# A change to a kernel

A Trainium2 kernel in raw Bass. Each change is traced through the code before it is run; then its result is given, and at the end why.

## The inputs

From the reference program:

~~~python
kernel_name = 'mk_cond_resid_d4_seqx_r4_a94a6c'
~~~

The reference program's inputs, by name, type and shape:

~~~text
x: float32 [4, 512, 256]
cond_8: float32 [4, 8]
L0_cond_skill_gate: float32 [8, 256, 1024]
L0_cond_skill_up: float32 [8, 256, 1024]
L0_cond_skill_down: float32 [8, 1024, 256]
L0_cond_shared_gate: float32 [256, 1024]
L0_cond_shared_up: float32 [256, 1024]
L0_cond_shared_down: float32 [1024, 256]
L1_cond_W_up: float32 [8, 512, 256]
L1_cond_b_up: float32 [8, 512]
L1_cond_W_gate: float32 [8, 512, 256]
L1_cond_b_gate: float32 [8, 512]
L1_cond_W_down: float32 [8, 256, 512]
L1_cond_b_down: float32 [8, 256]
L2_cond_weight: float32 [8, 256, 256]
L2_cond_mask: float32 [256, 256]
L2_cond_bias: float32 [256]
L3_cond_W_base: float32 [256, 256]
L3_cond_b_base: float32 [256]
L3_cond_As: float32 [8, 16, 256]
L3_cond_Bs: float32 [8, 256, 16]
~~~

## The kernel

This version passes the check below. Parts that the changes do not touch are left out, as marked.

~~~python
import numpy as np
import concourse.bass as bass
from concourse import mybir
from contextlib import ExitStack
F32 = mybir.dt.float32
F32R = mybir.dt.float32r
I32 = mybir.dt.int32
U32 = mybir.dt.uint32
ALU = mybir.AluOpType
ACT = mybir.ActivationFunctionType
AX = mybir.AxisListType
P = 128
B, S, D = 4, 512, 256
E = 8
I0 = 1024
H1 = 512
R = 16
KD = D // P
NQ = S // P
MLP_CHUNKS = I0 // P
CH = 3 * MLP_CHUNKS
C1 = H1 // P
# ... lines 23 to 25 left out
KIND = 2 * 3
SCALE = 1.0 / 12
# ... lines 28 to 34 stand in the diff
OUT_AT = 8
# ... lines 36 to 45 stand in the diff
    return 0 if first(b) else b * (CH + 2 * C1) - C1
def hiddens_before(b):
    return 0 if first(b) else b * (CH + C1) - C1
def splits_done(b, i):
    return b * (CH - 2) + i + 1
def tails_before(b):
    return b * 3 - 1 + len(PREPS) if not first(b) else len(PREPS)
# ... lines 53 to 65 left out
ORDER = {later: list(SCHED[later][0]) for later in SCHED}
def hidden_of(b, i):
# ... lines 68 to 79 stand in the diff
    return m - 3 if m >= 4 else m // 2 - 1
def raw_slot(p):
# ... lines 82 to 86 left out
def build(nc, t):
    ctx = ExitStack()
    with ctx:
        def sb(name, shape, dt=F32):
            return ctx.enter_context(nc.sbuf_tensor(name, shape, dt))
        def sem(name):
            return ctx.enter_context(nc.semaphore(name))
# ... lines 94 to 99 left out
        x_nat = early[:, :].rearrange("p (b q d) -> p b q d", b=B, q=NQ)
        w2_raw = early[:, :].rearrange("p (g k d) -> p g (k d)", g=E, k=KD)
        x_hi = sb("x_hi", [P, KD, B * S], F32R)
        x_lo = sb("x_lo", [P, KD, B * S], F32R)
        xs = sb("xs", [P, KD, S])
        xs_hi = sb("xs_hi", [P, KD, S], F32R)
        xs_lo = sb("xs_lo", [P, KD, S], F32R)
        hid = sb("hid", [P, 2, S])
        hid_hi = sb("hid_hi", [P, 2, S], F32R)
        hid_lo = sb("hid_lo", [P, 2, S], F32R)
        raw_up1 = sb("raw_up1", [P, C1, D])
        raw_gate1 = sb("raw_gate1", [P, C1, D])
        raw_down1 = sb("raw_down1", [P, KD, H1])
        w1_hi = sb("w1_hi", [P, C1, KIND, P], F32R)
        w1_lo = sb("w1_lo", [P, C1, KIND, P], F32R)
        a2 = sb("a2", [P, KD * D])
        a2_hi = sb("a2_hi", [P, KD * D], F32R)
        a2_lo = sb("a2_lo", [P, KD * D], F32R)
        c3 = sb("c3", [P, KD * D])
        c3_hi = sb("c3_hi", [P, KD * D], F32R)
        c3_lo = sb("c3_lo", [P, KD * D], F32R)
        ca_hi = sb("ca_hi", [P, KD * D], F32R)
        ca_lo = sb("ca_lo", [P, KD * D], F32R)
# ... lines 123 to 141 left out
        bias_all = sb("bias_all", [P, B, D])
        out_sb = sb("out_sb", [P, NQ, D])
        bias_diag = out_sb[0:B, :, :]
        ident = sb("ident", [P, P])
# ... lines 146 to 153 stand in the diff
        expo = sb("expo", [B, E])
        zsum = sb("zsum", [B, 1])
# ... lines 156 to 159 left out
        pick = sb("pick", [B, PICK])
        wsum = sb("wsum", [B, 1])
# ... lines 162 to 177 stand in the diff
        bank_b = [ctx.enter_context(nc.psum_tensor(f"bank_b{n}", [P, S], F32)) for n in range(2)]
        out0 = ctx.enter_context(nc.psum_tensor("out0", [P, KD, S], F32))
# ... lines 180 to 188 stand in the diff
        w1_in = sem("w1_in")
        rows_moved = sem("rows_moved")
        last_stored = sem("last_stored")
        const_pool = sem("const_pool")
# ... lines 193 to 197 left out
        split_hi = sem("split_hi")
        split_lo = sem("split_lo")
        a_ready = sem("a_ready")
        b_ready = sem("b_ready")
        act_ready = sem("act_ready")
        hid_ready = sem("hid_ready")
        hid_hi_ready = sem("hid_hi_ready")
        hid_lo_ready = sem("hid_lo_ready")
        down_done = sem("down_done")
        turn_lo = sem("turn_lo")
        turn_hi = sem("turn_hi")
        tail_ready = sem("tail_ready")
        tail_free = sem("tail_free")
        l3_hi = sem("l3_hi")
        x_hi_ready = sem("x_hi_ready")
        xsum_ready = sem("xsum_ready")
        xs_ready = sem("xs_ready")
        xs_hi_ready = sem("xs_hi_ready")
        xs_lo_ready = sem("xs_lo_ready")
        a2_step = sem("a2_step")
        weights_f = sem("weights_f")
        weights_hi = sem("weights_hi")
        weights_lo = sem("weights_lo")
        bias1_staged = sem("bias1_staged")
# ... lines 222 to 227 stand in the diff
                eng.wait_ge(semaphore, value)
        def batch_cols(b):
            return bass.ds(b * S, S)
        def split_slots(i):
            if i < 2:
                return res_hi[:, i], res_lo[:, i]
            s = (i - 2) % W_SLOTS
            return w_hi[:, s], w_lo[:, s]
        @block.sync
        def _(sp):
# ... lines 238 to 251 left out
            def expert_pieces(b, n):
                e = sp.value_load(chosen[0:1, bass.ds(b * 3 + n, 1)], min_val=0, max_val=E - 1)
                rows = [w[bass.ds(e, 1)].rearrange("a r c -> (a r) c") for w in skill]
                for p in range(4 * (n + 1), 4 * (n + 2)):
                    load_piece(p, splits_done(b, 2 * (p - RAW_SLOTS) + 1), *rows)
# ... lines 257 to 263 stand in the diff
                    sp.dma_start(raw[:, raw_slot(0), n:n + 2, cols],
                                 w.rearrange("(k p) i -> p k i", p=P)[:, :, cols]).then_inc(first_in[c], 16)
# ... lines 266 to 275 left out
            with sp.Fori(1, B) as b:
                for p in range(1, 4):
                    last = max(q for q in range(1, PIECES) if raw_slot(q) == raw_slot(p))
                    load_piece(p, splits_done(b - 1, 2 * last + 1), *shared)
# ... lines 280 to 286 stand in the diff
        @block.gpsimd
        def _(pool):
# ... lines 289 to 306 stand in the diff
                    .then_inc(turn_in, 16)
            pool.dma_start(a3, t["L3_cond_As"].rearrange("e r c -> (e r) c")).then_inc(l3_in, 16)
            row = lambda name: t[name].rearrange("(a n) -> a n", a=1)
            pool.dma_start(bias3_b[:, :], row("L3_cond_b_base").broadcast_to([B, D])).then_inc(rows_moved, 16)
            pool.dma_start(bias2_rows, row("L2_cond_bias").broadcast_to([P, D])).then_inc(l3_in, 16)
            pool.dma_start(bias2[:, :], t["L2_cond_bias"].rearrange("(k p) -> p k", p=P),
                           allow_slow_non_contiguous=True).then_inc(l3_in, 16)
# ... lines 314 to 319 left out
            def load_l1(b):
                e = pool.value_load(chosen[0:1, bass.ds(b * 3 + 2, 1)], min_val=0, max_val=E - 1)
                row = lambda name: t["L1_cond_" + name][bass.ds(e, 1)].rearrange("a r c -> (a r) c")
# ... lines 323 to 328 stand in the diff
                               out_sb[:, :, :]).then_inc(rows_moved, 16)
            pool.wait_ge(chosen_ready, 1)
            pool.wait_ge(tail_free, len(PREPS))
            load_l1(0)
            with pool.Fori(1, B) as b:
# ... lines 334 to 339 stand in the diff
        def _(act):
            def split(b, i):
                p = i // 2
                if i < 2:
                    act.wait_ge(first_in[i], 48)
                else:
                    act.wait_ge(raw_in[raw_slot(p)], 64 * raw_uses(b, p))
                if i >= 2:
                    if i - W_SLOTS >= 2:
                        wait(act, down_done, hiddens_before(b) + hidden_of(b, i - W_SLOTS) + 1)
                    elif not first(b):
                        last = max(c for c in range(CH) if c >= 2 and (c - i) % W_SLOTS == 0)
                        act.wait_ge(down_done, hiddens_before(b) - CH + last + 1)
                nc.scalar.activation(split_slots(i)[0], raw[:, raw_slot(p), :, (i % 2) * P:(i % 2 + 1) * P],
                                     ACT.Copy).then_inc(split_hi, 1)
            def activate(b, n, pair, func, bias=None):
# ... lines 356 to 358 left out
                nc.scalar.activation(hid[:, n % 2], bank_a[pair % 2][:, :], func, **kw).then_inc(act_ready, 1)
            def hidden_hi(b, n):
                act.wait_ge(hid_ready, hiddens_before(b) + n + 1)
                wait(act, down_done, hiddens_before(b) + n - 1)
# ... lines 363 to 370 stand in the diff
                    act.wait_ge(l3_in, 48)
                    nc.scalar.activation(a3_hi[:, :], a3, ACT.Copy).then_inc(l3_hi, 1)
                    act.wait_ge(tail_free, PREPS.index(("turn",)) + 1)
                    nc.scalar.activation(b3_y_hi[:, :], b3_y, ACT.Copy).then_inc(l3_hi, 1)
# ... lines 375 to 380 left out
            def l1_chunks(b, n0, pair0):
                for c in range(C1):
                    if c == 0:
                        act.wait_ge(bias1_staged, b)
                    activate(b, n0 + c, pair0 + c, ACT.Silu, bias1[:, c:c + 1])
                    hidden_hi(b, n0 + c)
# ... lines 387 to 398 stand in the diff
                    act.wait_ge(hid_lo_ready, hiddens_before(B) + last_of_slot(m))
                    nc.scalar.activation(hid[slot], bank_a[m % 2][:, 0:HALF], ACT.Silu,
                                         bias=bias1[:, m % C1:m % C1 + 1]).then_inc(act_ready, 1)
# ... lines 402 to 409 stand in the diff
                    activate(b, n, pair, ACT.Gelu_apprx_tanh)
                    if i + SPLIT_AHEAD < CH:
                        split(b, i + SPLIT_AHEAD)
                    hidden_hi(b, n)
                    if first(b) and i in PREP_AT:
                        prep_hi(PREP_AT[i])
# ... lines 416 to 421 stand in the diff
                            residual_hi(b, 1)
                    if i == C_AT:
# ... lines 424 to 445 stand in the diff
                dve.wait_ge(split_hi, splits_done(b, i))
                hi, lo = split_slots(i)
                nc.vector.tensor_tensor(lo, raw[:, raw_slot(i // 2), :, (i % 2) * P:(i % 2 + 1) * P],
                                        hi.bitcast(F32), ALU.subtract).then_inc(split_lo, 1)
            def hidden(b, n, pair, weight=None, bias=None):
                dve.wait_ge(act_ready, hiddens_before(b) + n + 1)
                dve.wait_ge(b_ready, pairs_before(b) + pair + 1)
                tile, bank = hid[:, n % 2], bank_b[pair % 2][:, :]
                if bias is not None:
                    ins = nc.vector.scalar_tensor_tensor(tile, bank, bias, tile, ALU.add, ALU.mult)
# ... lines 456 to 472 left out
            def l1_chunks(b, n0, pair0):
                for c in range(C1):
                    if c == 0:
                        dve.wait_ge(bias1_staged, b)
# ... lines 477 to 484 stand in the diff
            def a2_steps(b, i):
# ... lines 486 to 491 left out
                elif n < E:
                    ins = nc.vector.scalar_tensor_tensor(a2[:, :], w2_raw[:, n, :], mine[:, 5 + n:6 + n], a2[:, :],
                                                         ALU.mult, ALU.add)
                elif n == E:
                    ins = nc.vector.tensor_tensor(a2[:, :], a2[:, :], mask_nat[:, :], ALU.mult)
                else:
                    for k in range(KD):
                        block_k = a2[:, k * D + k * P:k * D + (k + 1) * P]
                        ins = nc.vector.tensor_tensor(block_k, block_k, ident[:, :], ALU.add)
# ... lines 501 to 503 left out
            def c3_sum(b):
                dve.wait_ge(tail_ready, tails_before(b) + product_of(b, "c"))
# ... lines 506 to 548 stand in the diff
                    dve.wait_ge(b_ready, pairs_before(B) + m + 1)
                    nc.vector.scalar_tensor_tensor(hid[slot], bank_b[m % 2][:, 0:HALF], bias1[:, C1 + c:C1 + c + 1],
                                                   hid[slot], ALU.add, ALU.mult).then_inc(hid_ready, 1)
# ... lines 552 to 575 stand in the diff
                ins.then_inc(prep_step, 1)
                dve.wait_ge(prep_step, steps[0])
            def prep(what):
# ... lines 579 to 581 left out
                if what[0] == "x":
                    for k in range(KD):
                        cols = batch_cols(what[1])
                        dve.wait_ge(x_hi_ready, 2 * what[1] + k + 1)
                        ins = nc.vector.tensor_tensor(x_lo[:, k, cols], tail[:, k, :], x_hi[:, k, cols].bitcast(F32),
                                                      ALU.subtract)
                elif what[0] == "route":
                    sums = tail[:, 0, 0:B * PICK]
                    nc.vector.tensor_copy(chosen[0:1, :].rearrange("p (b n) -> p b n", n=3),
                                          sums[0:1, :].rearrange("p (b n) -> p b n", n=PICK)[:, :, 2:5])\
# ... lines 592 to 603 stand in the diff
                        block_k = base_t[:, k, k * P:(k + 1) * P]
                        nc.vector.tensor_tensor(block_k, block_k, ident[:, :], ALU.add)
# ... lines 606 to 627 left out
            def step(ins):
                route_steps[0] += 1
                ins.then_inc(route_step, 1)
                dve.wait_ge(route_step, route_steps[0])
# ... lines 632 to 636 left out
            def route_shares():
# ... lines 638 to 646 left out
                nc.vector.tensor_copy(pick[:, 2:4], arg_p[:, 0:2])
                nc.vector.tensor_copy(pick[:, 4:5], arg_l[:, 0:1])
# ... lines 649 to 660 stand in the diff
                    if i == MLP_CHUNKS:
# ... lines 662 to 669 left out
                    if with_tail:
                        if i == 0:
# ... lines 672 to 677 stand in the diff
                            x2(b, hidden_of(b, L1_AFTER) + C1)
                        if i == OUT_AT:
# ... lines 680 to 692 stand in the diff
                        x_sum(b)
# ... lines 694 to 708 stand in the diff
            def product(out, w_hi_, w_lo_, v_hi, v_lo, start, stop):
                nc.tensor.matmul(out, w_hi_, v_hi, start=start, stop=False)
                nc.tensor.matmul(out, w_hi_, v_lo, start=False, stop=False)
                return nc.tensor.matmul(out, w_lo_, v_hi, start=False, stop=stop)
            def gate_up(b, pair, weights, v_hi, v_lo):
                hi, lo = weights
# ... lines 715 to 719 left out
            def down(b, n, weights, banks, start, stop):
# ... lines 721 to 726 left out
                for j in range(KD):
                    ins = nc.tensor.matmul(banks[:, j, :], hi[:, 4 + j], hid_lo[:, n % 2], start=False, stop=stop)
                ins.then_inc(down_done, 1)
# ... lines 730 to 736 stand in the diff
                        ins = nc.tensor.transpose(bank_a[pair % 2][:, (2 * n + k) * P:(2 * n + k + 1) * P],
                                                  w[:, c, k * P:(k + 1) * P], ident[:, :])
                ins.then_inc(a_ready, 1)
# ... lines 740 to 743 left out
            def wait_pair_free(b, pair):
                if pair >= 2:
                    what, i = ORDER[not first(b)][pair - 2]
                    if what == "turn":
                        pe.wait_ge(turn_lo, C1 * b + i + 1)
                    else:
# ... lines 750 to 760 stand in the diff
                if i == 0 and not first(b):
                    pe.wait_ge(xs_ready, 4 * (b - 1) + 2)
# ... lines 763 to 768 stand in the diff
                    pe.wait_ge(xs_lo_ready, 4 * (b - 1) + 2)
# ... lines 770 to 793 left out
            def x4_tiles(tiles, bank_of):
                for q in tiles:
                    rows = slice(q * P, (q + 1) * P)
                    for k in range(KD):
# ... lines 798 to 817 stand in the diff
                                          xs_hi[:, k, cols], xs_lo[:, k, cols], k == 0, k == KD - 1)
                        ins.then_inc(done, 1)
                def down_half(m):
                    h, c = m // C1, m % C1
                    cols, slot = slice(h * HALF, (h + 1) * HALF), half_slot(m)
                    pe.wait_ge(hid_lo_ready, hiddens_before(B) + m + 1)
# ... lines 824 to 870 stand in the diff
                                            ident[:, :])
# ... lines 872 to 884 left out
            def batch(b, with_tail):
                for i in range(CH):
# ... lines 887 to 909 left out
                    if i == C_AT:
# ... lines 911 to 926 stand in the diff
          "L1_cond_b_gate", "L1_cond_W_down", "L1_cond_b_down", "L2_cond_weight", "L2_cond_mask", "L2_cond_bias",
# ... lines 928 to 943 left out
~~~

## The check

Each version is built for the chip and then run in the instruction-level simulator with its race detector on. The run must end, and the outputs must be finite and agree with the reference within bounds. A version can fail by a data race, a semaphore race, a deadlock, NaN or inf, wrong values, a read of memory that it has not written, or a refusal by the build. The simulator fills memory that was never written with NaN and refuses most reads of bytes that still belong to an earlier tile.

## Change 1, to the kernel above

~~~diff
--- before.py
+++ after.py
@@ -28,7 +28,7 @@
 LORA_SCALE = 32.0 / R
 PICK = 5 + E
 HALF = S // 2
-PREP_AT = {1: ("route",), 2: ("x", 1), 3: ("x", 2), 4: ("x", 3), 5: ("cols",), 6: ("turn",), 8: ("bias",), 9: ("rows",)}
+PREP_AT = {1: ("route",), 2: ("x", 1), 3: ("x", 2), 4: ("x", 3), 5: ("turn",), 8: ("bias",), 9: ("rows",)}
 PREPS = [("x", 0)] + [PREP_AT[i] for i in sorted(PREP_AT)]
 L1_AFTER = 5
 X2_AT = L1_AFTER + 1
@@ -36,10 +36,12 @@
 C_AT = 11
 A_FROM = 9
 A_SPLIT_AT = A_FROM + E + 2
-CA_AT = A_SPLIT_AT + 1
+CA_AT = CH - 1
+CA_SPLIT_AT = 1
 XSUM_AT = 22
 TURN_AT = 17
 SPLIT_AHEAD = 2
+WARM = (7, 6)
 def first(b):
     return isinstance(b, int) and b == 0
 def pairs_before(b):
@@ -68,12 +70,10 @@
     return SCHED[not first(b)][1]["L0", i]
 def pair_of(b, what, i):
     return SCHED[not first(b)][0][what, i]
-ROUTE_STEPS = 15
+ROUTE_STEPS = 13
 A_STEPS = E + 3
 def product_of(b, what):
     return ("out", "c", "ca").index(what) + 1 - first(b)
-def part_of(m, halves):
-    return (slice(None), slice(None), slice(m * HALF, (m + 1) * HALF)) if halves else (slice(None), m)
 def half_slot(m):
     return slice(None), (m % 4) // 2, slice((m % 2) * HALF, (m % 2 + 1) * HALF)
 def last_of_slot(m):
@@ -146,8 +146,6 @@
         ones = sb("ones", [B, P])
         expand = sb("expand", [E, P])
         logits = sb("logits", [B, E])
-        iota_i = sb("iota_i", [B, E], I32)
-        iota_f = sb("iota_f", [B, E])
         top_l = sb("top_l", [B, 8])
         arg_l = sb("arg_l", [B, 8], U32)
         neg_max = sb("neg_max", [B, 1])
@@ -162,16 +160,13 @@
         wrec = sb("wrec", [B, 1])
         wnorm = sb("wnorm", [B, 2])
         wpart = sb("wpart", [B, 2])
-        warm = hid[:, 0, :]
-        onehot = sb("onehot", [B, E])
+        warm = hid[:, 0, 0:P]
         pick_diag = sb("pick_diag", [B, B, PICK])
         picks = sb("picks", [P, B, PICK])
         chosen = sb("chosen", [1, B * 3], I32)
-        cond_oh_t = sb("cond_oh_t", [E, 2, B])
+        cond_t = sb("cond_t", [E, B])
         y_lora = sb("y_lora", [P, B])
-        bias1_nat = raw_up1[0:E, :, :].rearrange("e c d -> e (c d)")
-        bias1_down = sb("bias1_down", [E, D])
-        bias1_all = sb("bias1_all", [P, B, 2 * C1 + KD])
+        bias1_raw = sb("bias1_raw", [P, 2 * C1 + KD])
         bias1 = sb("bias1", [P, 2 * C1 + KD])
         mine = sb("mine", [P, PICK])
         bank_a = [ctx.enter_context(nc.psum_tensor(f"bank_a{n}", [P, S], F32)) for n in range(2)]
@@ -180,9 +175,9 @@
         tail = ctx.enter_context(nc.psum_tensor("tail", [P, KD, S], F32))
         raw_in = [sem(f"raw_in{s}") for s in range(RAW_SLOTS)]
         first_in = [sem(f"first_in{c}") for c in range(2)]
-        x_in = [sem(f"x_in{b}") for b in range(B)]
+        x0_in = [sem(f"x0_in{k}") for k in range(KD)]
+        x_in = [None] + [sem(f"x_in{b}") for b in range(1, B)]
         cond_in = sem("cond_in")
-        bias1_in = sem("bias1_in")
         w2_in = sem("w2_in")
         turn_in = sem("turn_in")
         l3_in = sem("l3_in")
@@ -222,6 +217,12 @@
         mine_staged = sem("mine_staged")
         out_ready = sem("out_ready")
         warm_ready = sem("warm_ready")
+        x0_turned = sem("x0_turned")
+        bank0_done = sem("bank0_done")
+        end_hi = sem("end_hi")
+        end_f = sem("end_f")
+        end_lo = sem("end_lo")
+        end_rows = sem("end_rows")
         block = ctx.enter_context(nc.Block())
         def wait(eng, semaphore, value):
             if not (isinstance(value, int) and value <= 0):
@@ -257,7 +258,7 @@
             x_rows = t["x"].rearrange("b (p q) d -> b p q d", q=NQ)
             for k in range(KD):
                 cols = slice(k * P, (k + 1) * P)
-                sp.dma_start(x_nat[:, 0, :, cols], x_rows[0][:, :, cols]).then_inc(x_in[0], 16)
+                sp.dma_start(x_nat[:, 0, :, cols], x_rows[0][:, :, cols]).then_inc(x0_in[k], 16)
             for c in range(2):
                 cols = slice(c * P, (c + 1) * P)
                 for n, w in ((0, shared[0]), (2, shared[1])):
@@ -280,7 +281,7 @@
                 expert_pieces(b, 0)
                 expert_pieces(b, 1)
             for h in range(2):
-                sp.wait_ge(out_ready, 2 * (B - 1) + h + 1)
+                sp.wait_ge(out_ready, 2 * (B - 1) + 1 + 2 * h)
                 sp.dma_start(t["out"][B - 1].rearrange("(p q) d -> p q d", q=NQ)[:, 2 * h:2 * h + 2],
                              out_sb[:, 2 * h:2 * h + 2, :]).then_inc(last_stored, 16)
             sp.wait_ge(last_stored, 32)
@@ -289,18 +290,14 @@
             pool.dma_start(logits[:, :], t["cond_8"]).then_inc(cond_in, 16)
             nc.gpsimd.memset(ident[:, :], 0.0).then_inc(const_pool, 1)
             nc.gpsimd.memset(expand[:, :], 1.0).then_inc(const_pool, 1)
-            nc.gpsimd.iota(iota_i[:, :], pattern=[[1, E]], base=0, channel_multiplier=0).then_inc(const_pool, 1)
-            pool.wait_ge(const_pool, 3)
+            pool.wait_ge(const_pool, 2)
             nc.gpsimd.affine_select(out=ident[:, :], in_=ident[:, :], compare_op=ALU.not_equal, fill=1.0, base=0,
                                     pattern=[[-1, P]], channel_multiplier=1).then_inc(const_pool, 1)
             nc.gpsimd.affine_select(out=expand[:, :], in_=expand[:, :], compare_op=ALU.is_ge, fill=0.0, base=0,
                                     pattern=[[1, P]], channel_multiplier=-R).then_inc(const_pool, 1)
-            pool.wait_ge(const_pool, 5)
+            pool.wait_ge(const_pool, 4)
             nc.gpsimd.affine_select(out=expand[:, :], in_=expand[:, :], compare_op=ALU.is_ge, fill=0.0, base=R - 1,
                                     pattern=[[-1, P]], channel_multiplier=R).then_inc(const_pool, 1)
-            for place, name in ((bias1_nat[:, 0:H1], "b_up"), (bias1_nat[:, H1:2 * H1], "b_gate"),
-                                (bias1_down[:, :], "b_down")):
-                pool.dma_start(place, t["L1_cond_" + name]).then_inc(bias1_in, 16)
             pool.dma_start(base_nat, t["L3_cond_W_base"].rearrange("(k p) d -> p k d", p=P)).then_inc(turn_in, 16)
             for k in range(KD):
                 pool.dma_start(b3_nat[:, k], t["L3_cond_Bs"][:, k * P:(k + 1) * P, :].rearrange("e o r -> o e r"))\
@@ -323,6 +320,11 @@
                 pool.dma_start(raw_up1[:, :, :], row("W_up").rearrange("(p c) d -> p c d", c=C1)).then_inc(w1_in, 16)
                 pool.dma_start(raw_gate1[:, :, :], row("W_gate").rearrange("(p c) d -> p c d", c=C1)).then_inc(w1_in, 16)
                 pool.dma_start(raw_down1[:, :, :], row("W_down").rearrange("(j p) h -> p j h", p=P)).then_inc(w1_in, 16)
+                for n, name in enumerate(("b_up", "b_gate")):
+                    pool.dma_start(bias1_raw[:, n * C1:(n + 1) * C1], t["L1_cond_" + name][bass.ds(e, 1)]
+                                   .rearrange("a (p c) -> p (a c)", c=C1)).then_inc(w1_in, 16)
+                pool.dma_start(bias1_raw[:, 2 * C1:], t["L1_cond_b_down"][bass.ds(e, 1)].rearrange("a (j p) -> p (a j)", p=P),
+                               allow_slow_non_contiguous=True).then_inc(w1_in, 16)
             def store(b):
                 pool.wait_ge(out_ready, 2 * (b + 1))
                 pool.dma_start(t["out"][bass.ds(b, 1)].rearrange("a (p q) d -> p (a q) d", q=NQ),
@@ -334,6 +336,7 @@
                 store(b - 1)
                 pool.wait_ge(turn_hi, 2 * C1 * b)
                 pool.wait_ge(turn_lo, C1 * b)
+                pool.wait_ge(bias1_staged, b)
                 load_l1(b)
             pool.wait_ge(rows_moved, 16 * B)
         @block.scalar
@@ -363,8 +366,11 @@
                 nc.scalar.activation(hid_hi[:, n % 2], hid[:, n % 2], ACT.Copy).then_inc(hid_hi_ready, 1)
             def prep_hi(what):
                 if what[0] == "x":
-                    act.wait_ge(tail_ready, PREPS.index(what) + 1)
-                    for k in range(KD):
+                    for k in range(KD):
+                        if what[1] == 0 and k == 0:
+                            act.wait_ge(x0_turned, 1)
+                        else:
+                            act.wait_ge(tail_ready, PREPS.index(what) + 1)
                         nc.scalar.activation(x_hi[:, k, batch_cols(what[1])], tail[:, k, :], ACT.Copy)\
                             .then_inc(x_hi_ready, 1)
                 if what[0] == "bias":
@@ -387,12 +393,12 @@
             def weights_split_hi(hi, whole, ready):
                 act.wait_ge(*ready)
                 nc.scalar.activation(hi[:, :], whole, ACT.Copy).then_inc(weights_hi, 1)
-            def residual_hi(b, stage, halves=False, parts=(0, 1)):
-                for m in parts:
-                    act.wait_ge(xs_ready, 4 * (b - 1) + 2 * stage + m + 1)
-                    part = part_of(m, halves)
-                    nc.scalar.activation(xs_hi[part], xs[part], ACT.Copy).then_inc(xs_hi_ready, 1)
+            def residual_hi(b, stage):
+                for k in range(KD):
+                    act.wait_ge(xs_ready, 4 * (b - 1) + 2 * stage + k + 1)
+                    nc.scalar.activation(xs_hi[:, k], xs[:, k], ACT.Copy).then_inc(xs_hi_ready, 1)
             def last_l1():
+                act.wait_ge(bias1_staged, B)
                 for m in range(2 * C1):
                     slot = half_slot(m)
                     act.wait_ge(a_ready, pairs_before(B) + m + 1)
@@ -402,8 +408,8 @@
                     act.wait_ge(hid_ready, hiddens_before(B) + m + 1)
                     act.wait_ge(down_done, hiddens_before(B) + last_of_slot(m))
                     nc.scalar.activation(hid_hi[slot], hid[slot], ACT.Copy).then_inc(hid_hi_ready, 1)
-                    if m == C1 + 1:
-                        residual_hi(B, 1, True, (0,))
+                    if m == CA_SPLIT_AT:
+                        weights_split_hi(ca_hi, tail[:, 1, :], (tail_ready, tails_before(B)))
             def batch(b, with_tail):
                 for i in range(CH):
                     n, pair = hidden_of(b, i), pair_of(b, "L0", i)
@@ -416,6 +422,8 @@
                     if with_tail:
                         if i == 0:
                             residual_hi(b, 0)
+                        if i == CA_SPLIT_AT:
+                            weights_split_hi(ca_hi, tail[:, 1, :], (tail_ready, tails_before(b)))
                         if i == L1_AFTER:
                             l1_chunks(b, n + 1, pair + 1)
                         if i == X2_AT:
@@ -424,22 +432,18 @@
                         weights_split_hi(c3_hi, c3[:, :], (weights_f, b + 1))
                     if i == A_SPLIT_AT:
                         weights_split_hi(a2_hi, a2[:, :], (a2_step, A_STEPS * (b + 1)))
-                    if i == CA_AT:
-                        weights_split_hi(ca_hi, tail[:, 1, :], (tail_ready, tails_before(b) + product_of(b, "ca")))
                     if TURN_AT <= i < TURN_AT + C1:
                         turn_chunk_hi(b, i - TURN_AT)
             act.wait_ge(route_step, 3)
             nc.scalar.activation(expo[:, :], logits[:, :], ACT.Exp, bias=neg_max[:, :],
                                  accum_out=zsum[:, :]).then_inc(exp_done, 1)
+            split(0, 0)
             prep_hi(("x", 0))
-            split(0, 0)
             split(0, 1)
             batch(0, False)
             with act.Fori(1, B) as b:
                 batch(b, True)
-            residual_hi(B, 0, halves=True)
             last_l1()
-            residual_hi(B, 1, True, (1,))
         @block.vector
         def _(dve):
             def split(b, i):
@@ -477,8 +481,8 @@
                     hidden(b, n0 + c, pair0 + c, bias=bias1[:, C1 + c:C1 + c + 1])
                     hidden_lo(b, n0 + c)
             def stage_bias1(b):
-                nc.vector.tensor_copy(bias1[:, :], bias1_all[:, bass.ds(b - 1, 1)].rearrange("p a c -> p (a c)"))\
-                    .then_inc(bias1_staged, 1)
+                dve.wait_ge(w1_in, 96 * b)
+                nc.vector.tensor_copy(bias1[:, :], bias1_raw[:, :]).then_inc(bias1_staged, 1)
             def stage_mine(b):
                 nc.vector.tensor_copy(mine[:, :], picks[:, bass.ds(b, 1)].rearrange("p a c -> p (a c)"))\
                     .then_inc(mine_staged, 1)
@@ -506,43 +510,57 @@
                 nc.vector.tensor_tensor(c3[:, :], tail[:, 0, :], base_t[:, :, :].rearrange("p k d -> p (k d)"), ALU.add)\
                     .then_inc(weights_f, 1)
             def weights_split_lo(b, n, hi, lo, whole):
-                dve.wait_ge(weights_hi, 3 * b + n + 1)
+                dve.wait_ge(weights_hi, 3 * b + n)
                 nc.vector.tensor_tensor(lo[:, :], whole, hi[:, :].bitcast(F32), ALU.subtract).then_inc(weights_lo, 1)
-            def residual_lo(b, stage, halves=False, parts=(0, 1)):
-                for m in parts:
-                    dve.wait_ge(xs_hi_ready, 4 * (b - 1) + 2 * stage + m + 1)
-                    part = part_of(m, halves)
-                    nc.vector.tensor_tensor(xs_lo[part], xs[part], xs_hi[part].bitcast(F32), ALU.subtract)\
+            def residual_lo(b, stage):
+                for k in range(KD):
+                    dve.wait_ge(xs_hi_ready, 4 * (b - 1) + 2 * stage + k + 1)
+                    nc.vector.tensor_tensor(xs_lo[:, k], xs[:, k], xs_hi[:, k].bitcast(F32), ALU.subtract)\
                         .then_inc(xs_lo_ready, 1)
             def x_sum(b):
                 for k in range(KD):
                     cols = batch_cols(b)
                     nc.vector.tensor_tensor(xs[:, k], x_lo[:, k, cols].bitcast(F32), x_hi[:, k, cols].bitcast(F32),
                                             ALU.add).then_inc(xsum_ready, 1)
-            def x1(b, halves=False):
+            def x1(b):
                 dve.wait_ge(down_done, hiddens_before(b))
                 dve.wait_ge(xsum_ready, 2 * b)
-                for m in range(2):
-                    part = part_of(m, halves)
-                    nc.vector.tensor_tensor(xs[part], out0[part], xs[part], ALU.add).then_inc(xs_ready, 1)
-                residual_lo(b, 0, halves)
+                for k in range(KD):
+                    nc.vector.tensor_tensor(xs[:, k], out0[:, k, :], xs[:, k], ALU.add).then_inc(xs_ready, 1)
+                residual_lo(b, 0)
             def x2(b, n_last):
                 dve.wait_ge(down_done, hiddens_before(b) + n_last + 1)
                 for k in range(KD):
                     nc.vector.scalar_tensor_tensor(xs[:, k], tail[:, k, :], bias1[:, 2 * C1 + k:2 * C1 + k + 1],
                                                    xs[:, k], ALU.add, ALU.add).then_inc(xs_ready, 1)
                 residual_lo(b, 1)
-            def output_rows(b, h, bank):
-                row = bias_all[:, bass.ds(b - 1, 1)].broadcast_to([P, 2, D])
-                nc.vector.tensor_tensor(out_sb[:, 2 * h:2 * h + 2], bank.rearrange("p (q d) -> p q d", q=2), row,
+            def output_rows(b, q, tiles, sums):
+                row = bias_all[:, bass.ds(b - 1, 1)].broadcast_to([P, tiles, D])
+                nc.vector.tensor_tensor(out_sb[:, q:q + tiles], sums.rearrange("p (q d) -> p q d", q=tiles), row,
                                         ALU.add).then_inc(out_ready, 1)
             def output(b):
                 dve.wait_ge(tail_ready, tails_before(b) + product_of(b, "out"))
                 dve.wait_ge(rows_moved, 16 * b)
                 for h in range(2):
-                    output_rows(b, h, tail[:, h, :])
+                    output_rows(b, 2 * h, 2, tail[:, h, :])
+            def end_residual(stage, h, products, done):
+                cols, n = slice(h * HALF, (h + 1) * HALF), 2 * KD * stage + KD * h
+                def add(out, k):
+                    if stage == 0:
+                        return nc.vector.tensor_tensor(out, products[:, k, cols], xs[:, k, cols], ALU.add)
+                    return nc.vector.scalar_tensor_tensor(out, products[:, k, cols], bias1[:, 2 * C1 + k:2 * C1 + k + 1],
+                                                          xs[:, k, cols], ALU.add, ALU.add)
+                for k in range(KD):
+                    dve.wait_ge(*done[k])
+                    add(xs_hi[:, k, cols], k).then_inc(end_hi, 1)
+                for k in range(KD):
+                    add(xs[:, k, cols], k).then_inc(end_f, 1)
+                dve.wait_ge(end_hi, n + KD)
+                for k in range(KD):
+                    dve.wait_ge(end_f, n + k + 1)
+                    nc.vector.tensor_tensor(xs_lo[:, k, cols], xs[:, k, cols], xs_hi[:, k, cols].bitcast(F32),
+                                            ALU.subtract).then_inc(end_lo, 1)
             def last_tail():
-                dve.wait_ge(bias1_staged, B)
                 for m in range(2 * C1):
                     slot, c = half_slot(m), m % C1
                     dve.wait_ge(act_ready, hiddens_before(B) + m + 1)
@@ -552,24 +570,18 @@
                     dve.wait_ge(hid_hi_ready, hiddens_before(B) + m + 1)
                     nc.vector.tensor_tensor(hid_lo[slot], hid[slot], hid_hi[slot].bitcast(F32), ALU.subtract)\
                         .then_inc(hid_lo_ready, 1)
+                    if m == 0:
+                        end_residual(0, 1, out0, ((down_done, hiddens_before(B)),) * 2)
+                    if m == CA_SPLIT_AT:
+                        weights_split_lo(B, 0, ca_hi, ca_lo, tail[:, 1, :])
                     if m == C1 + 1:
-                        last_x2(0)
+                        end_residual(1, 0, tail, ((down_done, hiddens_before(B) + C1),) * 2)
+                end_residual(1, 1, out0, ((bank0_done, 2), (down_done, hiddens_before(B) + 2 * C1)))
                 dve.wait_ge(rows_moved, 16 * B)
-                last_rows(0)
-                last_x2(1)
-                last_rows(1)
-            def last_x2(h):
-                dve.wait_ge(down_done, hiddens_before(B) + (h + 1) * C1)
-                cols = slice(h * HALF, (h + 1) * HALF)
-                for k in range(KD):
-                    ins = nc.vector.scalar_tensor_tensor(xs[:, k, cols], (tail, out0)[h][:, k, cols],
-                                                         bias1[:, 2 * C1 + k:2 * C1 + k + 1], xs[:, k, cols],
-                                                         ALU.add, ALU.add)
-                ins.then_inc(xs_ready, 1)
-                residual_lo(B, 1, True, (h,))
-            def last_rows(h):
-                dve.wait_ge(tail_ready, tails_before(B) + h + 1)
-                output_rows(B, h, bank_a[h][:, :])
+                for n, (q, tiles, sums) in enumerate(((0, 2, bank_a[0][:, :]), (2, 1, bank_a[1][:, 0:D]),
+                                                      (3, 1, bank_b[1][:, 0:D]))):
+                    dve.wait_ge(end_rows, n + 1)
+                    output_rows(B, q, tiles, sums)
             steps = [0]
             def chain(ins):
                 steps[0] += 1
@@ -592,12 +604,9 @@
                         .then_inc(chosen_ready, 1)
                     chain(nc.vector.tensor_copy(picks[:, :, :].rearrange("p b n -> p (b n)"), sums))
                     stage_mine(0)
-                    ins = nc.vector.tensor_copy(cond_oh_t[:, :, :].rearrange("e n b -> e (n b)"), tail[0:E, 1, 0:2 * B])
-                elif what[0] == "cols":
-                    nc.vector.tensor_scalar(y_lora[:, :], tail[:, 0, 0:B], LORA_SCALE, None, ALU.mult)
-                    ins = nc.vector.tensor_copy(bias1_all[:, :, :],
-                                                tail[:, 1, 0:(2 * C1 + KD) * B].rearrange("p (c b) -> p b c", b=B))
+                    ins = nc.vector.tensor_copy(cond_t[:, :], tail[0:E, 1, 0:B])
                 elif what[0] == "turn":
+                    nc.vector.tensor_scalar(y_lora[:, :], tail[:, 0, D:D + B], LORA_SCALE, None, ALU.mult)
                     nc.vector.tensor_copy(b3_t[:, :], tail[:, 0, 0:D])
                     chain(nc.vector.tensor_copy(base_t[:, :, :].rearrange("p k d -> p (k d)"), tail[:, 1, :]))
                     for k in range(KD):
@@ -649,12 +658,10 @@
                 nc.vector.tensor_copy(pick[:, 5:PICK], logits[:, :])
                 step(nc.vector.scalar_tensor_tensor(pick[:, 0:2], wnorm[:, :], 1.0 - SCALE, wpart[:, :],
                                                     ALU.mult, ALU.add))
-                dve.wait_ge(const_pool, 4)
-                step(nc.vector.tensor_copy(iota_f[:, :], iota_i[:, :]))
-                step(nc.vector.tensor_scalar(onehot[:, :], iota_f[:, :], pick[:, 4:5], None, ALU.is_equal))
+                dve.wait_ge(const_pool, 3)
                 step(nc.vector.tensor_tensor(pick_diag[:, :, :], pick[:, :].unsqueeze(1).broadcast_to([B, B, PICK]),
                                              ident[0:B, 0:B].unsqueeze(2).broadcast_to([B, B, PICK]), ALU.mult))
-                assert route_steps[0] == ROUTE_STEPS
+                assert route_steps[0] == ROUTE_STEPS, route_steps
             def batch(b, with_tail):
                 for i in range(CH):
                     n, pair = hidden_of(b, i), pair_of(b, "L0", i)
@@ -672,6 +679,8 @@
                             x1(b)
                             stage_mine(b)
                             stage_bias1(b)
+                        if i == CA_SPLIT_AT:
+                            weights_split_lo(b, 0, ca_hi, ca_lo, tail[:, 1, :])
                         if i == L1_AFTER:
                             l1_chunks(b, n + 1, pair + 1)
                         if i == X2_AT:
@@ -680,13 +689,11 @@
                             output(b)
                     if i == C_AT:
                         c3_sum(b)
-                        weights_split_lo(b, 0, c3_hi, c3_lo, c3[:, :])
+                        weights_split_lo(b, 1, c3_hi, c3_lo, c3[:, :])
                     if A_FROM <= i <= A_FROM + E + 1:
                         a2_steps(b, i)
                     if i == A_SPLIT_AT:
-                        weights_split_lo(b, 1, a2_hi, a2_lo, a2[:, :])
-                    if i == CA_AT:
-                        weights_split_lo(b, 2, ca_hi, ca_lo, tail[:, 1, :])
+                        weights_split_lo(b, 2, a2_hi, a2_lo, a2[:, :])
                     if TURN_AT <= i < TURN_AT + C1:
                         turn_chunk_lo(b, i - TURN_AT)
                     if i == XSUM_AT:
@@ -694,15 +701,17 @@
             nc.vector.memset(warm, 0.0).then_inc(warm_ready, 1)
             nc.vector.memset(ones[:, :], 1.0).then_inc(const_dve, 1)
             route_maximum()
+            split(0, 0)
             prep(("x", 0))
-            split(0, 0)
             split(0, 1)
             route_shares()
             batch(0, False)
             with dve.Fori(1, B) as b:
                 batch(b, True)
             stage_bias1(B)
-            x1(B, halves=True)
+            dve.wait_ge(xsum_ready, 2 * B)
+            end_residual(0, 0, out0, ((bank0_done, 1), (down_done, hiddens_before(B))))
+            dve.wait_ge(bias1_staged, B)
             last_tail()
         @block.tensor
         def _(pe):
@@ -730,7 +739,7 @@
             def turn_chunk(b, c):
                 pair = pair_of(b, "turn", c)
                 if c == 0:
-                    pe.wait_ge(w1_in, 48 * (b + 1))
+                    pe.wait_ge(w1_in, 96 * (b + 1))
                 wait_pair_free(b, pair)
                 for n, w in enumerate((raw_up1, raw_gate1)):
                     for k in range(KD):
@@ -750,11 +759,28 @@
                         pe.wait_ge(hid_ready, hiddens_before(b) + SCHED[not first(b)][1][what, i] + 1)
                 elif not first(b):
                     pe.wait_ge(hid_ready, hiddens_before(b) - 1 + pair)
+            def first_gate_up():
+                (hi, lo), cols = split_slots(0), slice(0, S)
+                banks = ((bank_a[0][:, :], 0), (bank_b[0][:, :], 2))
+                pe.wait_ge(split_hi, 1)
+                for k in range(KD):
+                    pe.wait_ge(x_hi_ready, k + 1)
+                    for bank, n in banks:
+                        nc.tensor.matmul(bank, hi[:, n + k], x_hi[:, k, cols], start=k == 0, stop=False)
+                pe.wait_ge(split_lo, 1)
+                for bank, n in banks:
+                    for k in range(KD):
+                        nc.tensor.matmul(bank, lo[:, n + k], x_hi[:, k, cols], start=False, stop=False)
+                pe.wait_ge(tail_free, 1)
+                for (bank, n), done in zip(banks, (a_ready, b_ready)):
+                    for k in range(KD):
+                        ins = nc.tensor.matmul(bank, hi[:, n + k], x_lo[:, k, cols], start=False, stop=k == KD - 1)
+                    ins.then_inc(done, 1)
             def l0_gate_up(b, i):
+                if first(b) and i == 0:
+                    return first_gate_up()
                 if i >= 2 or first(b):
                     pe.wait_ge(split_lo, splits_done(b, i))
-                if first(b) and i == 0:
-                    pe.wait_ge(tail_free, 1)
                 gate_up(b, pair_of(b, "L0", i), split_slots(i),
                         lambda k: x_hi[:, k, batch_cols(b)], lambda k: x_lo[:, k, batch_cols(b)])
             def l0_down(b, i):
@@ -763,6 +789,13 @@
                 down(b, hidden_of(b, i), split_slots(i), out0, i == 0, i == CH - 1)
             def last_down(b):
                 down(b, -1, split_slots(CH - 1), out0, False, True)
+            def last_down_banks():
+                hi, lo = split_slots(CH - 1)
+                tile = (hiddens_before(B) - 1) % 2
+                pe.wait_ge(hid_lo_ready, hiddens_before(B))
+                for j, done in ((0, bank0_done), (1, down_done)):
+                    product(out0[:, j, :], hi[:, 4 + j], lo[:, 4 + j], hid_hi[:, tile], hid_lo[:, tile], False, True)\
+                        .then_inc(done, 1)
             def l1_gate_up(b, c, pair):
                 if c == 0:
                     pe.wait_ge(turn_lo, C1 * b)
@@ -798,20 +831,32 @@
                         cols = slice(k * D, (k + 1) * D)
                         ins = product(bank_of(q), xs_hi[:, k, rows], xs_lo[:, k, rows], ca_hi[:, cols], ca_lo[:, cols],
                                       k == 0, k == KD - 1)
-                ins.then_inc(tail_ready, 1)
+                return ins
             def x4(b):
                 pe.wait_ge(xs_lo_ready, 4 * (b - 1) + 4)
-                x4_tiles(range(NQ), lambda q: tail[:, q // 2, (q % 2) * D:(q % 2 + 1) * D])
+                x4_tiles(range(NQ), lambda q: tail[:, q // 2, (q % 2) * D:(q % 2 + 1) * D]).then_inc(tail_ready, 1)
             def last_tail():
+                def first_halves():
+                    items = ((0, 0), (0, 2), (1, 0), (1, 2))
+                    place = lambda m, n: (bank_b if n else bank_a)[m][:, 0:HALF]
+                    for k in range(KD):
+                        pe.wait_ge(end_hi, k + 1)
+                        for m, n in items:
+                            if k == 0 and n == 0:
+                                pe.wait_ge(hid_ready, hiddens_before(B) + m - 1)
+                            nc.tensor.matmul(place(m, n), w1_hi[:, m, n + k], xs_hi[:, k, 0:HALF], start=k == 0, stop=False)
+                            nc.tensor.matmul(place(m, n), w1_lo[:, m, n + k], xs_hi[:, k, 0:HALF], start=False, stop=False)
+                    pe.wait_ge(end_lo, KD)
+                    for m, n in items:
+                        for k in range(KD):
+                            ins = nc.tensor.matmul(place(m, n), w1_hi[:, m, n + k], xs_lo[:, k, 0:HALF],
+                                                   start=False, stop=k == KD - 1)
+                        ins.then_inc(b_ready if n else a_ready, 1)
                 def gate_up_half(m):
                     h, c = m // C1, m % C1
                     cols = slice(h * HALF, (h + 1) * HALF)
-                    if c == 0:
-                        pe.wait_ge(xs_lo_ready, 4 * (B - 1) + h + 1)
-                    if m >= 2:
-                        pe.wait_ge(hid_ready, hiddens_before(B) + m - 1)
-                    else:
-                        pe.wait_ge(hid_ready, hiddens_before(B) + m - 1)
+                    pe.wait_ge(end_lo, KD * (h + 1))
+                    pe.wait_ge(hid_ready, hiddens_before(B) + m - 1)
                     for bank, n, done in ((bank_a, 0, a_ready), (bank_b, 2, b_ready)):
                         for k in range(KD):
                             ins = product(bank[m % 2][:, 0:HALF], w1_hi[:, c, n + k], w1_lo[:, c, n + k],
@@ -824,47 +869,58 @@
                     for j in range(KD):
                         ins = product((tail, out0)[h][:, j, cols], w1_hi[:, c, 4 + j], w1_lo[:, c, 4 + j],
                                       hid_hi[slot], hid_lo[slot], c == 0, c == C1 - 1)
+                        if m == 2 * C1 - 1 and j == 0:
+                            ins.then_inc(bank0_done, 1)
                     ins.then_inc(down_done, 1)
+                def last_x4():
+                    tiles = ((bank_a[1][:, 0:D], 2), (bank_b[1][:, 0:D], 3))
+                    rows = lambda q: slice(q * P, (q + 1) * P)
+                    for k in range(KD):
+                        cols = slice(k * D, (k + 1) * D)
+                        pe.wait_ge(end_hi, 3 * KD + k + 1)
+                        for bank, q in tiles:
+                            nc.tensor.matmul(bank, xs_hi[:, k, rows(q)], ca_hi[:, cols], start=k == 0, stop=False)
+                            nc.tensor.matmul(bank, xs_hi[:, k, rows(q)], ca_lo[:, cols], start=False, stop=False)
+                    pe.wait_ge(end_lo, 4 * KD)
+                    for bank, q in tiles:
+                        for k in range(KD):
+                            ins = nc.tensor.matmul(bank, xs_lo[:, k, rows(q)], ca_hi[:, k * D:(k + 1) * D],
+                                                   start=False, stop=k == KD - 1)
+                        ins.then_inc(end_rows, 1)
                 pe.wait_ge(turn_lo, C1 * B)
-                pe.wait_ge(weights_lo, 3 * B)
-                gate_up_half(0)
-                gate_up_half(1)
+                first_halves()
                 for m in range(2, 2 * C1):
                     gate_up_half(m)
+                    if m == 2:
+                        pe.wait_ge(weights_lo, 3 * B)
                     down_half(m - 2)
-                for h in range(2):
-                    if h:
-                        down_half(2 * C1 - 2)
-                        down_half(2 * C1 - 1)
-                    pe.wait_ge(xs_lo_ready, 4 * (B - 1) + 2 + h + 1)
-                    pe.wait_ge(hid_ready, hiddens_before(B) + 2 * C1 - 1 + h)
-                    x4_tiles((2 * h, 2 * h + 1), lambda q: bank_a[h][:, (q % 2) * D:(q % 2 + 1) * D])
+                down_half(2 * C1 - 2)
+                down_half(2 * C1 - 1)
+                pe.wait_ge(end_lo, 3 * KD)
+                x4_tiles((0, 1), lambda q: bank_a[0][:, q * D:(q + 1) * D]).then_inc(end_rows, 1)
+                last_x4()
             def prep(what):
                 use = PREPS.index(what)
                 wait(pe, tail_free, use)
                 one = lambda out, lhs, rhs: nc.tensor.matmul(out, lhs, rhs, start=True, stop=True)
                 if what[0] == "x":
                     b = what[1]
-                    pe.wait_ge(x_in[b], 16 if b else 32)
-                    for k in range(KD):
+                    if b:
+                        pe.wait_ge(x_in[b], 16)
+                    for k in range(KD):
+                        if b == 0:
+                            pe.wait_ge(x0_in[k], 16)
                         for q in range(NQ):
                             ins = nc.tensor.transpose(tail[:, k, q * P:(q + 1) * P], x_nat[:, b, q, k * P:(k + 1) * P],
                                                       ident[:, :])
+                        if b == 0 and k == 0:
+                            ins.then_inc(x0_turned, 1)
                 elif what[0] == "route":
                     pe.wait_ge(route_step, ROUTE_STEPS)
                     one(tail[:, 0, 0:B * PICK], ones[:, :], pick_diag[:, :, :].rearrange("p b n -> p (b n)"))
-                    one(tail[0:E, 1, 0:B], logits[:, :], ident[0:B, 0:B])
-                    ins = one(tail[0:E, 1, B:2 * B], onehot[:, :], ident[0:B, 0:B])
-                elif what[0] == "cols":
-                    pe.wait_ge(bias1_in, 48)
-                    one(tail[:, 0, 0:B], expand[:, :], cond_oh_t[:, 0])
-                    for c in range(2 * C1 + KD):
-                        if c < 2 * C1:
-                            part = bias1_nat[:, (c // C1) * H1:(c // C1 + 1) * H1].rearrange("e (h c) -> e c h", c=C1)[:, c % C1]
-                        else:
-                            part = bias1_down[:, (c - 2 * C1) * P:(c - 2 * C1 + 1) * P]
-                        ins = one(tail[:, 1, c * B:(c + 1) * B], part, cond_oh_t[:, 1])
+                    ins = one(tail[0:E, 1, 0:B], logits[:, :], ident[0:B, 0:B])
                 elif what[0] == "turn":
+                    one(tail[:, 0, D:D + B], expand[:, :], cond_t[:, :])
                     pe.wait_ge(turn_in, 48)
                     for j in range(KD):
                         nc.tensor.transpose(tail[:, 0, j * P:(j + 1) * P], b3_nat[:, j].rearrange("o e r -> o (e r)"),
@@ -911,16 +967,19 @@
                         c_product(b)
                     if i == CA_AT:
                         ca_product(b)
+            def warm_up(times):
+                for _ in range(times):
+                    nc.tensor.matmul(out0[:, 0, 0:P], warm, warm, start=True, stop=True)
             pe.wait_ge(warm_ready, 1)
-            for _ in range(2):
-                nc.tensor.matmul(out0[:, 0, :], warm[:, 0:P], warm, start=True, stop=True)
-            pe.wait_ge(const_pool, 6)
+            warm_up(WARM[0])
+            pe.wait_ge(const_pool, 5)
             pe.wait_ge(const_dve, 1)
             prep(("x", 0))
+            warm_up(WARM[1])
             batch(0, False)
             with pe.Fori(1, B) as b:
                 batch(b, True)
-            last_down(B)
+            last_down_banks()
             last_tail()
 INPUTS = ["x", "cond_8", "L0_cond_skill_gate", "L0_cond_skill_up", "L0_cond_skill_down", "L0_cond_shared_gate",
           "L0_cond_shared_up", "L0_cond_shared_down", "L1_cond_W_up", "L1_cond_b_up", "L1_cond_W_gate",
~~~

### Trace

1. Hunks in order.
- Constants: `PREP_AT` loses "cols", "turn" moves to 5, `CA_AT` becomes 23, and `CA_SPLIT_AT` = 1 and `WARM` are new. `ROUTE_STEPS` is 13.
- Buffers: iota, onehot, bias1_nat/down/all go; `cond_t` and `bias1_raw` [P,10] arrive; `warm` shrinks to 128 columns.
- Semaphores: `x0_in`, `x0_turned`, `bank0_done`, `end_hi/f/lo/rows` are new; `bias1_in` goes.
- SP: x0 pieces and the final `out_ready` waits.
- Pool: no iota, `const_pool` renumbered, six DMAs in `load_l1`, a new wait.
- ACT and DVE: x0 per bank, `split(0,0)` earlier, ca split in the next batch, `end_residual`, new row output.
- PE: `first_gate_up`, `last_down_banks`, `first_halves`, `last_x4`, "turn" takes the y_lora product, warm-ups.

2. Does `const_pool` still name the right producers? The memsets give 1 and 2, the ident select gives 3, and the expand selects give 4 and 5. DVE needs ident and waits 3; PE waits 5. The Pool waits (2, 4) precede the dependent selects. `route_shares` loses exactly two `step` calls, so 15 becomes 13, and `pick_diag` still follows the step on `pick[:, 0:2]`.

3. `PREPS` now has 8 entries. `tails_before(1)` = 3-1+8 = 10, which is 8 preps plus c and ca of batch 0. `tails_before(4)` = 19 = 8+2+9. Pool's `tail_free` wait uses `len(PREPS)` and follows.

4. "turn": the y_lora product fills tail bank 0 columns 256..259 and the b3 transposes fill 0..255, which are disjoint finished groups. `cond_t` [8,4] is written in "route", which PE's later `tail_free` wait covers. DVE copies y_lora before `chain(...)`, whose wait follows; its later reader is in left-out lines, as is the rest of "turn".

5. Bias loads: `b_up` "a (p c) -> p (a c)" puts b[4p+c] at partition p, the same element the removed `e (h c) -> e c h` gave. Down gives b[128j+p], also equal. Six DMAs make 96, and PE waits 96(b+1). `stage_bias1(b)` waits 96b; `load_l1(b)` comes only after `bias1_staged` b, so neither the bytes nor the count can run ahead. `stage_bias1(4)` waits 384, met by loads 0..3. A cycle? `load_l1(b-1)` needs staging b-1 and other work of the batches before b, so none.

6. x0: PE fills tail bank 0 and signals `x0_turned`; ACT reads it while PE fills bank 1. Those are different banks, so no collision. ACT's k=1 waits `tail_ready` 1. DVE waits `x_hi_ready` 1 and 2. Moving `split(0,0)` ahead on both engines asks only for `first_in[0]`, which SP issues unconditionally. The pieces for b≥1 use `x_in[b]` in left-out lines.

7. `first_gate_up`: banks a0 and b0 hold one open group each. The hi matmuls wait `split_hi` 1 and `x_hi_ready` k+1, the lo weights `split_lo` 1, and x_lo `tail_free` 1. Each bank gets hi·hi, lo·hi and hi·lo, with `start` only on its first matmul. a_ready and b_ready rise once each. Warm-ups read hid slot 0; ACT overwrites it only after `a_ready` 1, from a later matmul, and the Trainium skill's TensorE page has matmuls complete in program order. out0 is restarted by `l0_down` with start at i=0.

8. ca split numbering: ACT weights_hi runs c3=1, a2=2, ca(1)=3, c3=4, a2=5, ..., ca(4)=12. DVE waits 3b+n: c gives 1, a2 gives 2, ca(1) gives 3, and ca(4) gives 12. All match.

9. Can anyone overwrite tail bank 1 before the delayed split reads it? L1's down in batch b writes tail after the L1 `hid_hi_ready`, for which ACT had waited on the `hid_ready` produced by DVE at i=5; DVE read tail at i=1 and had waited for ACT's read. At the end PE waits `weights_lo` 12 at m=2, before `down_half(0)`. Can x4(b) read an old ca_lo? Its `xs_lo_ready` 4b comes from `x2` at i=6, later on DVE than i=1. Old ca is overwritten only after `tail_ready` `tails_before(b)`, which PE raises after x4(b-1). c3_hi is rewritten at the next i=11, after that same wait.

10. Last down: hiddens_before(4)=108 and tile is 107%2=1, matching the old `-1 % 2`. Bank 0 signals `bank0_done` 1, bank 1 `down_done` 108. DVE reads out0 bank 0 while PE writes bank 1: separate banks.

11. `end_residual` numbers: calls (0,0), (0,1), (1,0), (1,1) have n = 0, 2, 4, 6. Each raises end_hi, end_f and end_lo by 2, and each subtraction waits n+2 on end_hi and n+k+1 on end_f. The in-place `xs` add comes after the xs_hi adds that read the old xs. Each has one PSUM tensor input. xs_hi is now a DVE F32R write; lo takes the remainder of what was stored, through the bitcast.

12. Overwrites of xs_hi: call (1,0) on columns 0..255 waits `down_done` 112, after `gate_up_half(3)`. Call (1,1) on 256..511 waits `bank0_done` 2, raised in `down_half(7)`, after `gate_up_half(7)`. `down_half(4)` rewrites out0 after `end_lo` 4, so call (0,1) has finished reading it.

13. `first_halves`: four groups lie in a0, b0, a1, b1. The `hid_ready` waits are 107 and 108, as in the old halves; pairs_before(4)=124 is even, so m=0 uses bank 0. Circular? DVE finishes (0,0) before m=0, and (0,1) after the m=0 hidden; PE's m=0 and m=1 groups need only end_hi/end_lo 2. m=2 needs hid_ready 109. At m=5, DVE waits 112, which PE reaches after hid_lo m=3 and gate_up(5), whose hid_ready is 112. The chain advances.

14. Final rows: `down_half(7)` waits hid_lo 116, so every a/b bank has been read. Tiles 0 and 1 go to a0 after end_lo 6, tile 2 to a1, tile 3 to b1 after end_hi 7, 8 and end_lo 8. end_rows 1, 2, 3 match DVE. DVE reading a1 while PE completes b1 is on distinct banks. out_ready reaches 6 in the loop, then 7, 8, 9; SP waits 7 and 9. rows_moved 64 is bias3_b plus three stores.

15. No fault follows from the printed lines. The riskiest new access is the delayed read of tail bank 1, closed by `pe.wait_ge(weights_lo, 3 * B)` at the end and by DVE order before L1's hid_ready inside the loop. The remaining doubt is the left-out lines, such as the users of `x_in` and y_lora. The forecast is a pass.

Verdict before the run: it passes the check (chance of passing: 84 in 100).

### Result

The version passed the check.

## Why change 1 passed

A near version failed with a data race:

~~~text
PsumBankConflict: PSUM bank conflict (core 0): DVE READ(out0) and the earlier PE WRITE(out0) both use PSUM bank 4, partitions 0-31, and nothing orders them: the earlier instruction is PE instruction #2246 and engine DVE is only synchronized with PE instructions through #2243.
Prior Instruction I-3712 :  PE Matmult out=[dt.float32@out0_set+256:[[1024, 128], [1, 256]]] in=[dt.float32r@hid_hi_set+768:[[1024, 128], [1, 256]], dt.float32r@w_lo_set+1280:[[3072, 128], [1, 128]]] start_tensor_calc=False stop_tensor_calc=True tile_size=(128, 128) tile_position=(0, 0) 
[cut]
~~~

From that version to this one (the hunks that bear on the fault; 3 others are left out):

~~~diff
--- before.py
+++ after.py
@@ -543,5 +544,5 @@
                 for h in range(2):
                     output_rows(b, 2 * h, 2, tail[:, h, :])
-            def end_residual(stage, h, products):
+            def end_residual(stage, h, products, done):
                 cols, n = slice(h * HALF, (h + 1) * HALF), 2 * KD * stage + KD * h
                 def add(out, k):
@@ -551,4 +552,5 @@
                                                           xs[:, k, cols], ALU.add, ALU.add)
                 for k in range(KD):
+                    dve.wait_ge(*done[k])
                     add(xs_hi[:, k, cols], k).then_inc(end_hi, 1)
                 for k in range(KD):
@@ -570,13 +572,10 @@
                         .then_inc(hid_lo_ready, 1)
                     if m == 0:
-                        dve.wait_ge(down_done, hiddens_before(B))
-                        end_residual(0, 1, out0)
+                        end_residual(0, 1, out0, ((down_done, hiddens_before(B)),) * 2)
                     if m == CA_SPLIT_AT:
                         weights_split_lo(B, 0, ca_hi, ca_lo, tail[:, 1, :])
                     if m == C1 + 1:
-                        dve.wait_ge(down_done, hiddens_before(B) + C1)
-                        end_residual(1, 0, tail)
-                dve.wait_ge(down_done, hiddens_before(B) + 2 * C1)
-                end_residual(1, 1, out0)
+                        end_residual(1, 0, tail, ((down_done, hiddens_before(B) + C1),) * 2)
+                end_residual(1, 1, out0, ((bank0_done, 2), (down_done, hiddens_before(B) + 2 * C1)))
                 dve.wait_ge(rows_moved, 16 * B)
                 for n, (q, tiles, sums) in enumerate(((0, 2, bank_a[0][:, :]), (2, 1, bank_a[1][:, 0:D]),
@@ -710,8 +709,8 @@
             with dve.Fori(1, B) as b:
                 batch(b, True)
-            dve.wait_ge(half_down, 1)
+            stage_bias1(B)
             dve.wait_ge(xsum_ready, 2 * B)
-            end_residual(0, 0, out0)
-            stage_bias1(B)
+            end_residual(0, 0, out0, ((bank0_done, 1), (down_done, hiddens_before(B))))
+            dve.wait_ge(bias1_staged, B)
             last_tail()
         @block.tensor
@@ -791,14 +790,11 @@
             def last_down(b):
                 down(b, -1, split_slots(CH - 1), out0, False, True)
-            def last_down_halves():
+            def last_down_banks():
                 hi, lo = split_slots(CH - 1)
                 tile = (hiddens_before(B) - 1) % 2
                 pe.wait_ge(hid_lo_ready, hiddens_before(B))
-                for h, done in ((0, half_down), (1, down_done)):
-                    cols = slice(h * HALF, (h + 1) * HALF)
-                    for j in range(KD):
-                        ins = product(out0[:, j, cols], hi[:, 4 + j], lo[:, 4 + j], hid_hi[:, tile, cols],
-                                      hid_lo[:, tile, cols], False, h == 1)
-                    ins.then_inc(done, 1)
+                for j, done in ((0, bank0_done), (1, down_done)):
+                    product(out0[:, j, :], hi[:, 4 + j], lo[:, 4 + j], hid_hi[:, tile], hid_lo[:, tile], False, True)\
+                        .then_inc(done, 1)
             def l1_gate_up(b, c, pair):
                 if c == 0:
@@ -874,4 +870,6 @@
                         ins = product((tail, out0)[h][:, j, cols], w1_hi[:, c, 4 + j], w1_lo[:, c, 4 + j],
                                       hid_hi[slot], hid_lo[slot], c == 0, c == C1 - 1)
+                        if m == 2 * C1 - 1 and j == 0:
+                            ins.then_inc(bank0_done, 1)
                     ins.then_inc(down_done, 1)
                 def last_x4():
~~~

The tightest place is the start of the final residual. `end_residual(0, 0, out0, ...)` reads columns 0..255 of both `out0` banks, bank 0 while PE is still finishing the last down product.

`last_down_banks` completes each bank over all 512 columns. Bank j=0 raises `bank0_done` and bank j=1 raises `down_done`. The line `dve.wait_ge(*done[k])` holds each k to its own bank, so DVE reads bank 0 while PE writes only bank 1. The last stage does the same with `bank0_done` 2 and `down_done` 116.

The near version split by columns. `half_down` covered columns 0..255 of both banks, then PE wrote columns 256..511 of the same banks. The message shows this: DVE was synchronized through PE #2243. The conflicting #2246 writes `out0_set+256` from `w_lo`, which fits the third matmul after the first half, h=1 and j=0. The bytes are disjoint, but both accesses use bank 4, partitions 0-31.

The deciding rule is in the message and in the Trainium skill's PSUM page: accesses of two different engines to PSUM must be ordered by bank and quadrant, not by address, and even at disjoint columns of one bank and quadrant they still collide when nothing orders them.

On a chip. No chip run of this version is shown, and a pass in the simulator leaves that open.

The trace in hindsight. The forecast was right. Step 10 decided it: bank 0 signals first, and DVE reads it while PE writes bank 1. Step 14 applies the same separation to the final row banks; step 12 uses `bank0_done` 2 only for the overwrite of `xs_hi` and leaves the same bank question at the last stage unstated. Recounted: `hiddens_before(4)` = 108, `pairs_before(4)` = 124, `tails_before(4)` = 19, `weights_hi` 12, `w1_in` 384, final `out_ready` 9. Steps 4, 6 and 9 leaned in part on left-out lines (the y_lora reader, the `x_in` users, where x4 stands in the batch); the pass settles for the simulator the doubt that step 15 kept about them.

To carry over. When a PE result is handed to VectorE in pieces so that the read overlaps the remaining matmuls, check that each signalled piece covers every pending write to its whole PSUM bank and quadrant; a split by columns inside one bank leaves a conflict.
